# A change to a kernel

A Trainium2 kernel in Tile for eight cores. Each change is traced through the code before it is run; then its result is given, and at the end why.

## The inputs

From the reference program:

~~~python
kernel_name = 'mk_recurrent_d1_jaxref_r4_187eda'
~~~

The reference program's inputs, by name, type and shape, before any split over the cores:

~~~text
L0_attn_x: bfloat16 [2, 2048, 512]
L0_attn_norm_w: bfloat16 [512]
L0_attn_norm_b: bfloat16 [512]
L0_attn_x_proj_w: bfloat16 [256, 512]
L0_attn_dt_proj_w: bfloat16 [512, 128]
L0_attn_dt_proj_b: bfloat16 [512]
L0_attn_A_log: bfloat16 [512, 64]
L0_attn_D_param: bfloat16 [512]
L0_attn_out_proj_w: bfloat16 [512, 512]
L0_ffn_wa: bfloat16 [512, 16]
L0_ffn_rg: bfloat16 [16, 512, 256]
L0_ffn_rgb: bfloat16 [16, 256]
L0_ffn_rw1: bfloat16 [16, 512, 256]
L0_ffn_rb1: bfloat16 [16, 256]
L0_ffn_rw2: bfloat16 [16, 256, 512]
L0_ffn_rb2: bfloat16 [16, 512]
L0_ffn_sg: bfloat16 [2, 512, 256]
L0_ffn_sgb: bfloat16 [2, 256]
L0_ffn_sw1: bfloat16 [2, 512, 256]
L0_ffn_sb1: bfloat16 [2, 256]
L0_ffn_sw2: bfloat16 [2, 256, 512]
L0_ffn_sb2: bfloat16 [2, 512]
~~~

## The kernel

This version passes the check below. Parts that the changes do not touch are left out, as marked.

~~~python
import itertools
from concourse import mybir
import concourse.bass as bass
from concourse.masks import make_identity
from concourse.kernels.custom_comms.mesh import tile_mesh_allgather_device, tile_mesh_alltoall_device
F32 = mybir.dt.float32
BF = mybir.dt.bfloat16
AF = mybir.ActivationFunctionType
ALU = mybir.AluOpType
RG = [list(range(8))]
EPS = 1e-5
NT = 16
NR = 4
ND = 5
E_R, E_S = 16, 2
def input_shard_spec():
    own = ("core_b", "hbm")
    return {
        "L0_attn_dt_proj_w": (own, None),
        "L0_attn_dt_proj_b": (own,),
        "L0_attn_A_log": (own, None),
    }
def kernel(tc, ins, outs):
    nc = tc.nc
    V, A, G, T, S = nc.vector, nc.scalar, nc.gpsimd, nc.tensor, nc.sync
# ... lines 26 to 32 left out
    with tc.sbuf_pool(name="const", bufs=1) as cp, \
         tc.sbuf_pool(name="work", bufs=2) as wp, \
         tc.tile_pool(name="dram", bufs=1, space=bass.MemoryType.DRAM) as dp, \
# ... lines 36 to 38 left out
        def mtile(shape, dtype=F32):
            return psM.tile(shape, dtype, tag="m", name="m")
        xin = {}
        def front_load(i0, n):
            W = n * 128
            xt = wp.tile([128, 2, 512], BF, name="xt")
            xo = wp.tile([128, 2, 128], BF, name="xo")
# ... lines 46 to 54 left out
        xpw = wp.tile([128, 2, 512], BF, name="xpw", tag="big", bufs=1)
        S.dma_start(out=xpw[:], in_=g["attn_x_proj_w"].rearrange("(a p) d -> p a d", p=128))
        xin[0] = front_load(0, 2)
        A.preload_act_table_set("natural_log_exp_and_others")
        ident = cp.tile([128, 128], BF, name="ident")
        make_identity(nc, ident[:])
        ones = cp.tile([1, 128], BF, name="ones")
        V.memset(ones[:], 1.0)
        id3 = cp.tile([128, 192], BF, name="id3")
        V.tensor_copy(id3[:, 0:128], ident[:])
        V.tensor_tensor(id3[:, 128:192], ident[:, 0:64], ident[:, 64:128], op=ALU.add)
        nw = cp.tile([128, 4], BF, name="nw")
        nb = cp.tile([128, 4], BF, name="nb")
        dpar = cp.tile([128, 4], BF, name="dpar")
        for t_, k_ in ((nw, "attn_norm_w"), (nb, "attn_norm_b"), (dpar, "attn_D_param")):
            S.dma_start(out=t_[:], in_=g[k_].rearrange("(k p) -> p k", p=128))
        nwf = cp.tile([128, 4], F32, name="nwf")
        V.tensor_copy(nwf[:], nw[:])
        dparf = cp.tile([128, 4], F32, name="dparf")
        V.tensor_copy(dparf[:], dpar[:])
        wdr = cp.tile([128, 4, 128], BF, name="wdr")
        wB = cp.tile([128, 4, 64], BF, name="wB")
        wCd = cp.tile([128, 4, 2, 64], BF, name="wCd")
        wBd = cp.tile([128, 4, 2, 64], BF, name="wBd")
        wraw = wp.tile([128, 4, 256], BF, name="wraw", tag="xsT", bufs=1)
# ... lines 80 to 92 left out
        bdr = cp.tile([128, 1], F32, name="bdr")
        V.tensor_copy(bdr[:], psb[:, 0:1])
        bBn = cp.tile([128, 1], F32, name="bBn")
        bCn = cp.tile([128, 1], F32, name="bCn")
        bBbc = cp.tile([1, 64], BF, name="bBbc")
# ... lines 98 to 107 left out
        wown = cp.tile([128, 128], BF, name="wown")
        bown = cp.tile([128, 128], BF, name="bown")
        wob = wp.tile([128, 2, 128], BF, name="wob", bufs=1)
        dtb = cp.tile([1, 128], BF, name="dtb")
        S.dma_start(out=wob[:, 0, :], in_=g["attn_norm_w"][bass.ds(qoff, 128)].partition_broadcast(128))
        S.dma_start(out=wob[:, 1, :], in_=g["attn_norm_b"][bass.ds(qoff, 128)].partition_broadcast(128))
        def perm(t2):
            return t2.rearrange("p (h s c) -> p s h c", h=2, s=4)
        for t_, k_ in ((wown, 0), (bown, 1)):
            V.tensor_copy(t_[:].rearrange("p (s h c) -> p s h c", s=4, h=2), perm(wob[:, k_, :]))
        S.dma_start(out=dtb[:], in_=g["attn_dt_proj_b"].unsqueeze(0))
        dtw = wp.tile([128, 128], BF, name="dtw", bufs=1)
        S.dma_start(out=dtw[:], in_=g["attn_dt_proj_w"])
        dtwT = cp.tile([128, 128], BF, name="dtwT")
# ... lines 122 to 124 left out
        dtbp = cp.tile([1, 128], BF, name="dtbp")
        V.tensor_copy(dtbp[:].rearrange("p (s h c) -> p s h c", s=4, h=2), perm(dtb[:]))
        al = wp.tile([128, 64], BF, name="al", bufs=1)
        for s_ in range(4):
            S.dma_start(out=al[32 * s_:32 * s_ + 32, :], in_=g["attn_A_log"].rearrange("(h s c) n -> s h c n", h=2, s=4)[s_])
        ae = wp.tile([128, 64], BF, name="ae", bufs=1)
        A.activation(ae[:], al[:], AF.Exp)
        hm = wp.tile([128, 2, 2], F32, name="hm", bufs=1)
        for gh in range(2):
            V.tensor_reduce(hm[:, gh, :], ident[:].rearrange("p (G g h c) -> p g h G c", G=2, g=2, h=2)[:, gh], axis=mybir.AxisListType.XY, op=ALU.add)
        Ast = cp.tile([128, 2, 128], BF, name="Ast")
        for gh in range(2):
            for h in range(2):
                V.tensor_scalar(Ast[:, gh, 64 * h:64 * h + 64], ae[:], hm[:, gh, h:h + 1], -1.0, op0=ALU.mult, op1=ALU.mult)
        selq = cp.tile([64, 2, 128], BF, name="selq")
# ... lines 140 to 142 left out
        onec = cp.tile([64, 1], BF, name="onec")
        V.memset(onec[:], 1.0)
        bdD = [dp.tile([2, 64 * 4160], BF, name=f"bdD{i}") for i in range(ND)]
        XD = [dp.tile([3, 8, 17408], BF, name=f"XD{i}") for i in range(ND)]
        bcD = [dp.tile([128, 64], BF, name=f"bcD{i}") for i in range(8)]
        zt = wp.tile([128, 512], BF, name="zt", bufs=1)
        G.memset(zt[:], 0.0)
        def zero_fill(i):
            for e in range(3):
                S.dma_start(out=XD[i][e, :, 0:16384].rearrange("g (p f) -> p g f", p=32),
                            in_=zt[0:32].unsqueeze(1).to_broadcast([32, 8, 512]))
            for h in range(2):
                S.dma_start(out=bdD[i][h, 0:64 * 4096].rearrange("(p a f) -> p a f", p=64, a=8),
                            in_=zt[0:64].unsqueeze(1).to_broadcast([64, 8, 512]))
        NB = 8
        Cw = [[cp.tile([128, 64, 32], BF, name=f"Cw{i}_{o}") for o in range(2)] for i in range(1)]
        B2s = cp.tile([128, NB, 128], BF, name="B2s")
# ... lines 160 to 163 left out
        Hb = [cp.tile([128, 2 + 4096], BF, name=f"H{i}") for i in range(2)]
        p1 = cp.tile([128, 4096], BF, name="p1")
        for i in range(2):
            G.memset(Hb[i][:, 0:2], 0.0)
        carry0 = cp.tile([128, 2, 16], BF, name="carry0")
        V.memset(carry0[:], 0.0)
        def rstd(var, n, both, nm):
            v1 = wp.tile([128, n], F32, name=nm + "v1")
            V.tensor_scalar(v1[:], var, EPS, None, op0=ALU.add)
            if both:
                rv = wp.tile([128, n], F32, name=nm + "rv")
                V.reciprocal(rv[:], v1[:])
                V.tensor_tensor(rv[:], rv[:], var, op=ALU.mult)
                V.scalar_tensor_tensor(v1[:], rv[:], EPS, v1[:], op0=ALU.add, op1=ALU.mult)
            ln = wp.tile([128, n], F32, name=nm + "ln")
            A.activation(ln[:], v1[:], AF.Ln)
            r = wp.tile([128, n], F32, name=nm + "r")
            A.activation(r[:], ln[:], AF.Exp, scale=-0.5)
            return r
        fr = {}
        def front(i0, n):
            xt, xo = xin.pop(i0) if i0 in xin else front_load(i0, n)
            W = n * 128
            st = wp.tile([128, 4, 6], F32, name="st")
            mv = wp.tile([128, 4, 2], F32, name="mv")
            for j in range(n):
                V.bn_stats(st[:, j, :], xt[:, j, :])
                V.bn_aggr(mv[:, j, :], st[:, j, :])
            yield
            r = rstd(mv[:, 0:n, 1], n, True, "f")
            yield
            xs = xt
            xso = wp.tile([128, 2, 128], BF, name="xso")
            for j in range(n):
                V.tensor_scalar(xs[:, j, :], xt[:, j, :], mv[:, j, 0:1], r[:, j:j + 1], op0=ALU.subtract, op1=ALU.mult)
                V.tensor_scalar(xso[:, j, :].rearrange("p (s h c) -> p s h c", s=4, h=2), perm(xo[:, j, :]), mv[:, j, 0:1], r[:, j:j + 1], op0=ALU.subtract, op1=ALU.mult)
                yield
            xsT = wp.tile([128, 4, 256], BF, name="xsT", bufs=1)
            ps = mtile([128, 4, 256], BF)
            for j in range(n):
                for k in range(4):
                    T.transpose(ps[:, k, j * 128:(j + 1) * 128], xs[:, j, k * 128:(k + 1) * 128], ident[:])
            A.activation(xsT[:, :, 0:W], ps[:, :, 0:W], AF.Copy)
            if i0 >= 2 and i0 + n < NT:
                xin[i0 + n] = front_load(i0 + n, 2)
            yield
            ps = mtile([128, 2, 256])
            Bn = wp.tile([128, 2, 64], BF, name="Bn", bufs=3)
            drT = wp.tile([128, 256], BF, name="drT", bufs=1)
# ... lines 213 to 220 left out
            G.tensor_tensor(xso[:, 0:n, :], xso[:, 0:n, :], wown[:].unsqueeze(1).to_broadcast([128, n, 128]), op=ALU.mult)
            G.tensor_tensor(xso[:, 0:n, :], xso[:, 0:n, :], bown[:].unsqueeze(1).to_broadcast([128, n, 128]), op=ALU.add)
            ps = mtile([128, 256])
            for k in range(4):
                T.matmul(ps[:, 0:W], wCd[:, k, :, :].rearrange("p h n -> p (h n)"), xsT[:, k, 0:W], start=(k == 0), stop=(k == 3))
            Cn = wp.tile([128, 256], BF, name="Cn", bufs=3)
# ... lines 227 to 229 left out
            for j in range(n):
                for k in range(4):
                    for h in range(2):
                        T.matmul(psq[64 * h:64 * h + 64, j, :], xsT[:, k, j * 128 + 64:j * 128 + 128], wB[:, k, :], start=(k == 0), stop=False)
                for h in range(2):
                    T.matmul(psq[64 * h:64 * h + 64, j, :], ones[:, 0:64], bBbc[:], start=False, stop=True)
            b0 = i0 % NB
            for h in range(2):
# ... lines 238 to 240 left out
            for j in range(n):
                T.matmul(psz[:, j, :], drT[:, j * 128:(j + 1) * 128], dtwT[:], start=True, stop=False)
                T.matmul(psz[:, j, :], ones[:], dtbp[:], start=False, stop=True)
            rz = wp.tile([128, 2, 128], F32, name="rz", bufs=1)
            A.activation(rz[:, 0:n, :], psz[:, 0:n, :], AF.Relu)
            nz = wp.tile([128, 2, 128], F32, name="nz", bufs=1)
            A.activation(nz[:, 0:n, :], psz[:, 0:n, :], AF.Abs)
            bcp = wp.tile([64, 2, 64], BF, name="bcp", bufs=1)
# ... lines 249 to 255 left out
            qs = wp.tile([64, 2], F32, name="qs", bufs=4)
# ... lines 257 to 259 left out
            dt = wp.tile([128, 2, 128], BF, name="dt", bufs=1)
            V.tensor_tensor(dt[:, 0:n, :], rz[:, 0:n, :], nz[:, 0:n, :], op=ALU.add)
            dtx = wp.tile([128, 2, 128], BF, name="dtx", bufs=4)
# ... lines 263 to 268 left out
            dtD = wp.tile([128, 2, 256], BF, name="dtD")
# ... lines 270 to 285 left out
        def fl(t4):
            return t4[:].rearrange("p G c t -> p (G c) t")
        def mine(k):
            return fr[k // 2], 16 * (k % 2)
        def load_X(i):
            X = wp.tile([128, 3, 1024], BF, name="X", bufs=2)
            for e in range(3):
                S.dma_start(out=X[:, e, :], in_=XD[i % ND][e, :, 0:16384].rearrange("g (c f) -> g c f", c=16))
            return X
        def load(i, X=None):
            X = X or load_X(i)
            bd = wp.tile([128, 64, 64], BF, name="bd", bufs=2)
            for h in range(2):
                S.dma_start(out=bd[64 * h:64 * h + 64].rearrange("p t c -> p (t c)"), in_=bdD[i % ND][h, 0:64 * 4096].rearrange("(p f) -> p f", p=64))
            bd_t[i] = bd, X
        def pre_u1(k):
            i, gh = k // 2, k % 2
            bc = wp.tile([128, 2, 16, 64], BF, name="bc")
            src = bcD[i % 8][:].rearrange("(G r) t -> G r t", G=2)
            for h in range(2):
                r0 = 32 * gh + 16 * h
                S.dma_start(out=bc[64 * h:64 * h + 64].rearrange("p G c t -> p G (c t)"),
                            in_=src[:, r0:r0 + 16, :].rearrange("G r t -> G (r t)").partition_broadcast(64))
            hst.setdefault(k, {})["bc"] = bc
        def do_u1(k):
            qs, Bn, Cn, j, B2, dtx = fr[k // 2]
            bc = hst[k].pop("bc")
            u1 = wp.tile([128, 2, 16, 64], BF, name="u1", bufs=2)
            (V if k < 2 else G).tensor_tensor(fl(u1), fl(bc), Bn[:, j, :].unsqueeze(1).to_broadcast([128, 32, 64]), op=ALU.mult)
            hst.setdefault(k, {})["u1"] = u1
        def expo(k, e, jb):
            i, gh = k // 2, k % 2
            if jb == 0:
                hst.setdefault(k, {})[e] = wp.tile([128, 2, 16, 64], BF, name=f"E{e}", bufs=(2, 1, 2)[e])
            Eo = hst[k][e]
            X = bd_t[i][1]
            pa = psA.tile([128, 2, 512], F32, name="pa")
            for Gi in range(2):
                r0 = 64 * Gi
                T.matmul(pa[:, Gi, :], Ast[r0:r0 + 64, gh, :], X[r0:r0 + 64, e, jb * 512:(jb + 1) * 512], start=True, stop=True)
            A.activation(Eo[:, :, jb * 8:jb * 8 + 8, :].rearrange("p G c t -> p G (c t)"), pa[:], AF.Exp)
        def mmul(k):
            d = hst[k]
            V.tensor_tensor(fl(d["u1"]), fl(d[1]), fl(d["u1"]), op=ALU.mult)
            d["m"] = d["u1"]
        def mcorr(k):
            d = hst[k]
            corr = wp.tile([128, 2, 16], BF, name="corr")
            if k >= 2:
                o0 = 1 + (k % 2) * 2048
                d["cin"] = Hb[(k // 2 - 1) % 2][:, o0:o0 + 2048].rearrange("p (G c t) -> p G c t", G=2, c=16)[:, :, :, 63]
            else:
                d["cin"] = carry0[:]
            V.tensor_tensor(corr[:], d[2][:, :, :, 0], d["cin"], op=ALU.mult)
            V.memset(d[2][:, :, :, 0], 0.0)
            d["corr"] = corr
        def pvm(k, b8):
            d = hst[k]
            i, gh = k // 2, k % 2
            Gi, jb = b8 // 2, b8 % 2
            js = slice(jb * 8, jb * 8 + 8)
            cb = Gi * 32 + gh * 16 + jb * 8
            pv = psV.tile([128, 8, 64], F32, name="pv")
            T.matmul(pv[:], fr[i][4], bd_t[i][0][:, :, cb:cb + 8].rearrange("p t c -> p c t"), start=True, stop=False)
            T.matmul(pv[:].rearrange("p c t -> p (c t)"), ident[:], d["m"][:, Gi, js, :].rearrange("p c t -> p (c t)"), start=False, stop=False)
            T.matmul(pv[:, :, 0], ident[:], d["corr"][:, Gi, js], start=False, stop=True)
            d["pv", b8] = pv
        def scan(k, b8):
            d = hst[k]
            Gi, jb = b8 // 2, b8 % 2
            o0 = 1 + (k % 2) * 2048 + b8 * 512
            V.tensor_tensor_scan(Hb[k // 2 % 2][:, o0:o0 + 512],
                                 d[2][:, Gi, jb * 8:jb * 8 + 8, :].rearrange("p c t -> p (c t)"),
                                 d.pop(("pv", b8))[:].rearrange("p c t -> p (c t)"), initial=0.0, op0=ALU.mult, op1=ALU.add)
        def p1f(k):
            d = hst[k]
            H = Hb[k // 2 % 2]
            o0 = (k % 2) * 2048
            pk = p1[:, o0:o0 + 2048]
            V.tensor_tensor(pk, d[0][:].rearrange("p G c t -> p (G c t)"), H[:, o0:o0 + 2048], op=ALU.mult)
            V.tensor_tensor(pk.rearrange("p (G c t) -> p G c t", G=2, c=16)[:, :, :, 0], d[0][:, :, :, 0], d["cin"], op=ALU.mult)
            hst.pop(k)
        def ccopy(i):
            qs, Bn, Cn, j, B2, dtx = fr[i]
            for o in range(2):
                for h in range(2):
                    dst = Cw[0][o][64 * h:64 * h + 64].rearrange("p (a t) m -> p a (t m)", a=4)[:, :, h:h + 15 * 34 + 1:34]
                    G.tensor_copy(dst, Cn[64 * h:64 * h + 64, j * 128 + 64 * o:j * 128 + 64 * o + 64].rearrange("p (a b) -> p a b", a=4))
        cst = {}
        def contract(i, o):
            qs, Bn, Cn, j, B2, dtx = fr[i]
            rd = i // 4
            if o:
                if i % 4 == 0:
                    ysb_t[rd] = wp.tile([128, 8, 64], BF, name="ysb", bufs=4)
                Sq = wp.tile([64, 2, 128], BF, name="Sq")
                V.tensor_scalar(Sq[:], selq[:], qs[:, j:j + 1], None, op0=ALU.mult)
                cst[i] = Sq, mtile([128, 2, 64])
            Sq, py = cst[i]
            def at(base, t):
                return base.rearrange("p (gh G c t) -> p G gh c t", gh=2, G=2, c=16)[:, :, :, :, t]
            src = Hb[i % 2][:, 1:4097] if o else p1[:]
            if not o:
                for h in range(2):
                    T.matmul(py[:, 0, :], Sq[:, h, :], dtx[0:64, j, :].rearrange("p (s h c) -> p h s c", s=4, h=2)[:, h],
                             start=(h == 0), stop=False, skip_group_check=True)
            for b in range(16):
                for a in range(4):
                    t = a * 16 + b
                    T.matmul(py[32 * a:32 * a + 32, o, :], Cw[0][o][:, t, :], at(src, t),
                             start=(b == 0 and o == 1), stop=(b == 15), skip_group_check=True)
            if not o:
                A.activation(ysb_t[rd][:, 2 * (i % 4):2 * (i % 4) + 2, :], py[:], AF.Copy)
                cst.pop(i)
                if i + 1 < NT:
                    ccopy(i + 1)
        LAST = 2 * NT - 1
        def cycle(k):
            ct = k > 0 and k % 2 == 0
            i = k // 2 - 1
            nx, nx2 = k < LAST, k + 2 <= LAST
            if nx2:
                pre_u1(k + 2)
            if nx:
                expo(k + 1, 2, 0)
            scan(k, 0)
            fs()
            pvm(k, 2)
            if nx:
                expo(k + 1, 2, 1)
            scan(k, 1)
            if ct:
                contract(i, 1)
            pvm(k, 3)
            bs()
            if nx:
                expo(k + 1, 0, 0)
                mmul(k + 1)
            if nx2:
                do_u1(k + 2)
            fs()
            if nx:
                expo(k + 1, 0, 1)
            scan(k, 2)
            if ct:
                contract(i, 0)
            if nx:
                mcorr(k + 1)
            bs()
            if nx2:
                expo(k + 2, 1, 0)
            if k % 2 and (k + 3) // 2 < NT:
                load((k + 3) // 2)
            if nx:
                pvm(k + 1, 0)
            scan(k, 3)
            fs()
            if nx2:
                expo(k + 2, 1, 1)
            if nx:
                pvm(k + 1, 1)
            bs()
            p1f(k)
            fs()
            bs()
        xown = cp.tile([128, 4, 512], BF, name="xown")
        xn1 = cp.tile([128, 4, 512], BF, name="xn1")
        xn1T = cp.tile([128, 4, 512], BF, name="xn1T")
        gt = cp.tile([128, 4, 512], BF, name="gt")
        def ffn():
            for rd in range(NR):
                for bb in range(2):
                    S.dma_start(out=xown[64 * bb:64 * bb + 64, rd, :],
                                in_=xf[bass.DynSlice(bb * 2048 + rd * 512 + (pid // 2) * 128 + pid % 2, 64, 2), :])
# ... lines 460 to 462 left out
            st = wp.tile([128, 4, 6], F32, name="st")
            mv = wp.tile([128, 4, 2], F32, name="mv")
            for j in range(4):
                V.bn_stats(st[:, j, :], xown[:, j, :])
                V.bn_aggr(mv[:, j, :], st[:, j, :])
            r = rstd(mv[:, :, 1], 4, False, "o")
            for j in range(4):
                V.tensor_scalar(xn1[:, j, :], xown[:, j, :], mv[:, j, 0:1], r[:, j:j + 1], op0=ALU.subtract, op1=ALU.mult)
                ps = mtile([128, 4, 128], BF)
                for k in range(4):
# ... lines 473 to 475 left out
            for ee in range(0, 16, 4):
                zero_rows(0, 128, (ee,))
                yield
            wa = wp.tile([128, 4, 16], BF, name="wa", bufs=1)
            S.dma_start(out=wa[:], in_=g["ffn_wa"].rearrange("(k p) e -> p k e", p=128))
            psl = mtile([128, 4, 16])
            for j in range(4):
                for k in range(4):
                    T.matmul(psl[:, j, :], xn1T[:, k, j * 128:(j + 1) * 128], wa[:, k, :], start=(k == 0), stop=(k == 3))
            aff = wp.tile([128, 4, 16], F32, name="aff", bufs=1)
            A.activation(aff[:], psl[:], AF.Exp, scale=-1.0)
            V.tensor_scalar(aff[:], aff[:], 1.0, None, op0=ALU.add)
            V.reciprocal(aff[:], aff[:])
            yield
            comb = wp.tile([128, 4, 18], BF, name="comb", bufs=1)
            V.memset(comb[:], 1.0)
            oh = wp.tile([128, 2, 4, 16], BF, name="oh", bufs=1)
            ohs = wp.tile([128, 4, 16], BF, name="ohs", bufs=1)
            for j in range(4):
                m8 = wp.tile([128, 8], F32, name="m8")
                V.max(m8[:], aff[:, j, :])
                ssum = wp.tile([128, 1], F32, name="ssum")
                V.tensor_tensor(ssum[:], m8[:, 0:1], m8[:, 1:2], op=ALU.add)
                V.reciprocal(ssum[:], ssum[:])
                V.tensor_scalar(c12[:, j, :], m8[:, 0:2], ssum[:, 0:1], None, op0=ALU.mult)
                i8 = wp.tile([128, 8], mybir.dt.uint32, name="i8")
                V.max_index(i8[:], m8[:], aff[:, j, :])
                i8f = wp.tile([128, 2], F32, name="i8f")
                V.tensor_copy(i8f[:], i8[:, 0:2])
                for o in range(2):
                    V.tensor_scalar(oh[:, o, j, :], iot[:], i8f[:, o:o + 1], None, op0=ALU.is_equal)
                V.tensor_scalar(comb[:, j, 0:16], oh[:, 0, j, :], c12[:, j, 0:1], None, op0=ALU.mult)
                V.scalar_tensor_tensor(comb[:, j, 0:16], oh[:, 1, j, :], c12[:, j, 1:2], comb[:, j, 0:16], op0=ALU.mult, op1=ALU.add)
                if j % 2:
                    yield
            V.tensor_tensor(ohs[:], oh[:, 0], oh[:, 1], op=ALU.add)
            yield
            psp = mtile([128, 5, 16])
            for j in range(4):
                for jj in range(j + 1):
                    T.matmul(psp[:, j, :], (tri if jj == j else ones128)[:], ohs[:, jj, :], start=(jj == 0), stop=(jj == j))
            for jj in range(4):
                T.matmul(psp[:, 4, :], ones128[:], ohs[:, jj, :], start=(jj == 0), stop=(jj == 3))
            base = wp.tile([128, 5, 16], F32, name="base", bufs=1)
            V.tensor_copy(base[:], psp[:])
            V.tensor_tensor(base[:, 0:4, :], base[:, 0:4, :], iot512[:].unsqueeze(1).to_broadcast([128, 4, 16]), op=ALU.add)
            yield
            dstf = wp.tile([128, 2, 4], F32, name="dstf", bufs=1)
            for o in range(2):
                sel = wp.tile([128, 4, 16], F32, name="sel")
                V.tensor_tensor(sel[:], oh[:, o], base[:, 0:4, :], op=ALU.mult)
                V.tensor_reduce(dstf[:, o, :], sel[:], axis=mybir.AxisListType.X, op=ALU.add)
            V.tensor_copy(dsti[:], dstf[:])
            cntf = wp.tile([128, 1], F32, name="cntf", bufs=1)
# ... lines 530 to 537 left out
            gbr = wp.tile([36, 128], BF, name="gbr", bufs=1)
            b1r = wp.tile([36, 128], BF, name="b1r", bufs=1)
            for t_, dst, rn, sn in ((gbr, gbt, "ffn_rgb", "ffn_sgb"), (b1r, b1t, "ffn_rb1", "ffn_sb1")):
                S.dma_start(out=t_[0:32, :], in_=g[rn].rearrange("e (a f) -> (e a) f", a=2))
                S.dma_start(out=t_[32:36, :], in_=g[sn].rearrange("e (a f) -> (e a) f", a=2))
                ps = mtile([128, 36], BF)
                T.transpose(ps[:], t_[:], ident[0:36, 0:36])
                A.activation(dst[:].rearrange("p e a -> p (e a)"), ps[:], AF.Copy)
            S.dma_start(out=b2[0:16, :], in_=g["ffn_rb2"])
            S.dma_start(out=b2[16:18, :], in_=g["ffn_sb2"])
            for j in range(4):
                yield
                scatter(j)
            yield
        CAP = 512
        def scatter(j):
            for o in range(2):
                G.indirect_dma_start(out=Xd[:, :], out_offset=bass.IndirectOffsetOnAxis(ap=dsti[:, o, j:j + 1], axis=0),
                                     in_=xn1[:, j, :], in_offset=None)
        def zero_rows(lo, n, ees=(0, 4, 8, 12)):
            for ee in ees:
                S.dma_start(out=Xd[ee * CAP:(ee + 4) * CAP, :].rearrange("(e r) d -> r e d", e=4)[lo:lo + n],
                            in_=zt[:].unsqueeze(1).to_broadcast([128, 4, 512]))
        Xd = dp.tile([16 * CAP, 512], BF, name="Xd")
        Od = dp.tile([16 * CAP, 512], BF, name="Od")
        iot = cp.tile([128, 16], F32, name="iot")
        G.iota(iot[:], pattern=[[1, 16]], base=0, channel_multiplier=0, allow_small_or_imprecise_dtypes=True)
        iot512 = cp.tile([128, 16], F32, name="iot512")
        G.iota(iot512[:], pattern=[[CAP, 16]], base=0, channel_multiplier=0, allow_small_or_imprecise_dtypes=True)
        ones128 = cp.tile([128, 128], BF, name="ones128")
        V.memset(ones128[:], 1.0)
        tri = cp.tile([128, 128], BF, name="tri")
        G.affine_select(out=tri[:], in_=ones128[:], pattern=[[1, 128]], compare_op=ALU.is_gt, fill=0.0, base=0, channel_multiplier=-1)
        c12 = cp.tile([128, 4, 2], F32, name="c12")
        dsti = cp.tile([128, 2, 4], mybir.dt.uint32, name="dsti")
        cnti = cp.tile([128, 1], mybir.dt.uint32, name="cnti")
        combT = cp.tile([18, 512], BF, name="combT")
        gbt = cp.tile([128, 18, 2], F32, name="gbt")
        b1t = cp.tile([128, 18, 2], F32, name="b1t")
        b2 = cp.tile([18, 512], BF, name="b2")
        acc = cp.tile([128, 4, 512], F32, name="acc")
        def wload(e):
            rg, r1, ee = (g["ffn_rg"], g["ffn_rw1"], e) if e < 16 else (g["ffn_sg"], g["ffn_sw1"], e - 16)
            wg = wp.tile([128, 4, 256], BF, name="wg")
            w1 = wp.tile([128, 4, 256], BF, name="w1")
            S.dma_start(out=wg[:], in_=rg[ee].rearrange("(k p) f -> p k f", p=128))
            S.dma_start(out=w1[:], in_=r1[ee].rearrange("(k p) f -> p k f", p=128))
            return wg, w1
        def w2load(e, tag="w2"):
            r2, ee = (g["ffn_rw2"], e) if e < 16 else (g["ffn_sw2"], e - 16)
            w2 = wp.tile([128, 2, 512], BF, name="w2", tag=tag, bufs=3 if tag == "w2" else 2)
            S.dma_start(out=w2[:], in_=r2[ee].rearrange("(a p) d -> p a d", p=128))
            return w2
        def xload(e, ch):
            xe = wp.tile([128, 512], BF, name="xe")
            S.dma_start(out=xe[:], in_=Xd[e * CAP + ch * 128:e * CAP + ch * 128 + 128, :])
            return xe
        def pre_routed(e, ws, xe, gp, hp):
            xeT = wp.tile([128, 4, 128], BF, name="xeT")
            ps = mtile([128, 4, 128], BF)
            for k in range(4):
                T.transpose(ps[:, k, :], xe[:, k * 128:(k + 1) * 128], ident[:])
            A.activation(xeT[:], ps[:], AF.Copy)
            yield
            pg = mtile([128, 4, 128])
            for w in range(2):
                for a in range(2):
                    for k in range(4):
                        T.matmul(pg[:, 2 * w + a, :], ws[w][:, k, a * 128:(a + 1) * 128], xeT[:, k, :], start=(k == 0), stop=(k == 3))
            for w, b_, d_ in ((0, gbt, gp), (1, b1t, hp)):
                for a in range(2):
                    A.activation(d_[:, a, :], pg[:, 2 * w + a, :], AF.Identity, bias=b_[:, e, a:a + 1])
            yield
        def pre_shared(e, ws, gp, hp):
            for w_, b_, d_ in ((ws[0], gbt, gp), (ws[1], b1t, hp)):
                for a in range(2):
                    pg = mtile([128, 512])
                    for k in range(4):
                        T.matmul(pg[:], w_[:, k, a * 128:(a + 1) * 128], xn1T[:, k, :], start=(k == 0), stop=(k == 3))
                    A.activation(d_[:, a, :], pg[:], AF.Identity, bias=b_[:, e, a:a + 1])
                    yield
        def out_routed(e, ch, y, w2):
            po = mtile([128, 512])
            for a in range(2):
                T.matmul(po[:], y[:, a, :], w2[:, a, :], start=(a == 0), stop=(a == 1))
            ob = wp.tile([128, 512], BF, name="ob")
            A.activation(ob[:], po[:], AF.Copy)
            S.dma_start(out=Od[e * CAP + ch * 128:e * CAP + ch * 128 + 128, :], in_=ob[:])
            yield
        def moe():
            ws = wload(16)
            for ph in range(2):
                es = [16, 17, 0, 1, 2, 3] if ph == 0 else list(range(4, 16))
                yh = wp.tile([128, 2, 3072], BF, name="yh", tag="big", bufs=1)
                view = {}
                off = 0
                for e in es:
                    n = 1024 if e >= 16 else 256
                    view[e] = [yh[:, q, off:off + n].rearrange("p (a t) -> p a t", a=2) for q in range(2)]
                    off += n
                xe = xe1 if ph else None
                for n_, e in enumerate(es):
                    nxt = es[n_ + 1] if n_ + 1 < len(es) else (4 if ph == 0 else None)
                    wn = wload(nxt) if nxt is not None else None
                    xn = xload(nxt, 0) if nxt is not None and nxt < 16 and n_ + 1 < len(es) else None
                    if e >= 16:
                        yield from pre_shared(e, ws, *view[e])
                    else:
                        yield from pre_routed(e, ws, xe, *view[e])
                    ws, xe = wn, xn
                A.activation(yh[:, 0, :], yh[:, 0, :], AF.Gelu)
                if ph == 1:
                    overflow()
                A.preload_act_table_set("natural_log_exp_and_others")
                tags = ["w2", "w2", "w2", "wg", "w1", "w2"] if ph == 0 else ["w2", "w2", "w2", "wg", "w1", "wg", "w1"] * 2
                ahead = len(tags) - 1 if ph == 0 else 7
                w2q = [w2load(e, t_) for e, t_ in zip(es[:ahead], tags)]
                w2s = []
                for _ in range(3):
                    yield
                ym = iter(es)
                def ymult():
                    e = next(ym, None)
                    if e is not None:
                        V.tensor_tensor(view[e][0], view[e][0], view[e][1], op=ALU.mult)
                ymult()
                yield
                for n_, e in enumerate(es):
                    gp = view[e][0]
                    ymult()
                    w2 = w2q.pop(0)
                    if e >= 16:
                        w2s.append(w2)
                        if e == 17:
                            yield
                            for j in range(4):
                                for hf in range(2):
                                    cs = slice(hf * 256, hf * 256 + 256)
                                    ts = slice(j * 128, j * 128 + 128)
                                    po = mtile([128, 256])
                                    T.matmul(po[:], ident[:], xn1[:, j, cs], start=True, stop=False)
                                    T.matmul(po[:], combT[:, ts], b2[:, cs], start=False, stop=False)
                                    for q in range(2):
                                        for a in range(2):
                                            T.matmul(po[:], view[16 + q][0][:, a, ts], w2s[q][:, a, cs], start=False, stop=(q == 1 and a == 1))
                                    A.activation(acc[:, j, cs], po[:], AF.Copy)
                                    yield
                    else:
                        yield from out_routed(e, 0, gp, w2)
                    if ph == 0:
                        if n_ == 1:
                            w2q.append(w2load(es[5], tags[5]))
                    elif n_ + ahead < len(es):
                        w2q.append(w2load(es[n_ + ahead], tags[n_ + ahead]))
                xe1 = xload(4, 0) if ph == 0 else None
        def overflow():
            cnt = nc.values_load(cnti[0:1, 0:1], min_val=0, max_val=512)
            with tc.If(cnt > 128):
                for ch in range(1, CAP // 128):
                    zero_rows(ch * 128, 128)
                for j in range(4):
                    scatter(j)
                for ch in range(1, CAP // 128):
                    for e in range(16):
                        yo = wp.tile([128, 2, 2, 128], BF, name="yo", bufs=1)
                        for _ in pre_routed(e, wload(e), xload(e, ch), yo[:, 0], yo[:, 1]):
                            pass
                        A.activation(yo[:, 0], yo[:, 0], AF.Gelu)
                        V.tensor_tensor(yo[:, 0], yo[:, 0], yo[:, 1], op=ALU.mult)
                        for _ in out_routed(e, ch, yo[:, 0], w2load(e)):
                            pass
        def ffn_gate():
            gts = []
            def gather(j):
                gs = []
                for o in range(2):
                    gg = wp.tile([128, 512], BF, name=f"gg{o}", tag=("wg", "w1")[o])
                    G.indirect_dma_start(out=gg[:], out_offset=None, in_=Od[:, :],
                                         in_offset=bass.IndirectOffsetOnAxis(ap=dsti[:, o, j:j + 1], axis=0))
                    gs.append(gg)
                gts.append(gs)
            for _ in range(6):
                yield
            gather(0)
            yield
            gather(1)
            for _ in range(5):
                yield
            for j in range(4):
                for o in range(2):
                    V.scalar_tensor_tensor(acc[:, j, :], gts[j][o][:], c12[:, j, o:o + 1], acc[:, j, :], op0=ALU.mult, op1=ALU.add)
                yield
                ex = wp.tile([128, 512], F32, name="ex", bufs=1)
                A.activation(ex[:], acc[:, j, :], AF.Exp, scale=-1.0)
                A.activation(ex[:], ex[:], AF.Ln, bias=1.0)
                A.activation(ex[:], ex[:], AF.Exp, scale=-1.0)
                if j + 2 < 4:
                    gather(j + 2)
                yield
                V.tensor_tensor(gt[:, j, :], acc[:, j, :], ex[:], op=ALU.mult)
                yield
        WoTp = cp.tile([128, 4, 512], BF, name="WoTp")
        WoTD = cp.tile([128, 4, 512], BF, name="WoTD")
        def prep_out():
            wo = wp.tile([128, 4, 512], BF, name="wo", tag="big", bufs=1)
            S.dma_start(out=wo[:], in_=g["attn_out_proj_w"].rearrange("(a p) d -> p a d", p=128))
            for k in range(4):
                ps = mtile([128, 4, 128], BF)
                for a in range(4):
                    T.transpose(ps[:, a, :], wo[:, a, k * 128:(k + 1) * 128], ident[:])
                V.tensor_scalar(WoTD[:, k, :], ps[:].rearrange("p a o -> p (a o)"), dparf[:, k:k + 1], None, op0=ALU.mult)
                yield
            for qp in range(2):
                for h in range(2):
                    ps = mtile([128, 4, 128], BF)
                    for a in range(4):
                        for q2 in range(2):
                            d0 = (2 * qp + q2) * 128 + h * 64
                            T.transpose(ps[64 * q2:64 * q2 + 64, a, :], wo[:, a, d0:d0 + 64], ident[:])
                    V.tensor_copy(WoTp[:, qp * 2 + h, :], ps[:].rearrange("p a o -> p (a o)"))
                    yield
        def xd_part(rd, po):
            for k in range(4):
                T.matmul(po[:], xn1T[:, k, rd * 128:(rd + 1) * 128], WoTD[:, k, :], start=(k == 0), stop=False, skip_group_check=True)
            return po
        def finish(rd):
            ys = ysb_t.pop(rd)
            yr = wp.tile([128, 8, 64], BF, name="yr", bufs=1)
            tile_mesh_alltoall_device(tc, yr[:], ys[:], replica_groups=RG)
            for _ in range(8):
                yield
            if rd == NR - 1:
                po = xd_part(rd, psV.tile([128, 512], F32, name="po", tag="pv"))
            yT = wp.tile([128, 4, 128], BF, name="yT")
# ... lines 772 to 778 left out
            for bb in range(2):
                for qp in range(2):
                    for h in range(2):
                        lhs = yT[:, bb * 2 + qp, :].rearrange("p (t h) -> p h t", h=2)[:, h, :]
                        T.matmul(po[64 * bb:64 * bb + 64, :], lhs, WoTp[:, qp * 2 + h, :], start=False, stop=(qp == 1 and h == 1), skip_group_check=True)
            yield
            sg = wp.tile([128, 512], F32, name="sg", tag="ex", bufs=1)
            V.tensor_tensor(sg[:], po[:], gt[:, rd, :], op=ALU.mult)
            res = wp.tile([128, 512], BF, name="res", bufs=1)
            V.tensor_tensor(res[:], sg[:], xown[:, rd, :], op=ALU.add)
            allr = wp.tile([128, 8, 512], BF, name="allr", tag="big", bufs=1)
            tile_mesh_allgather_device(tc, allr[:], res[:], "R p f -> S p R f", replica_groups=RG)
# ... lines 791 to 794 left out
                S.dma_start(out=out[bb, rd * 512:(rd + 1) * 512, :].rearrange("(tt t o) d -> t tt o d", t=64, o=2),
                            in_=allr[64 * bb:64 * bb + 64].rearrange("p (tt o) d -> p tt o d", o=2))
        def back():
            yield from ffn()
            yield from prep_out()
            yield from moe()
            yield from ffn_gate()
            for rd in range(NR):
                while done[0] < 8 * rd + 8:
                    yield
                yield from finish(rd)
        def fronts():
            for i0 in range(4, NT, 2):
                if i0 < ND:
                    for i in range(i0, min(i0 + 2, ND)):
                        zero_fill(i)
                yield from front(i0, 2)
                while done[0] < 2 * i0 - 8:
                    waiting[0] = True
                    yield
                waiting[0] = False
            waiting[0] = True
            while True:
                yield
        done = [-1]
        waiting = [False]
        fq, bq = fronts(), back()
        def fs():
            next(fq)
            if waiting[0]:
                next(bq, None)
        def bs():
            next(bq, None)
        def need(i):
            while i < NT and i not in fr:
                next(fq)
        f0 = front(0, 2)
        next(f0)
        xin[2] = front_load(2, 2)
        zero_fill(0)
        zero_fill(1)
        while 0 not in fr:
            next(f0)
        X0 = load_X(0)
        pre_u1(0)
        for _ in f0:
# ... lines 841 to 848 left out
        f1 = front(2, 2)
        fq = itertools.chain(f1, fq)
        with tc.manual_schedule(engines={mybir.EngineType.PE, mybir.EngineType.Activation, mybir.EngineType.DVE, mybir.EngineType.SP, mybir.EngineType.Pool}):
            for k, e in ((0, 1), (0, 2), (0, 0), (1, 1)):
                for jb in range(2):
                    expo(k, e, jb)
                    next(fq)
                if e == 2:
                    mmul(0)
                    mcorr(0)
            ccopy(0)
# ... lines 860 to 872 left out
~~~

## The check

Each version is built for the chip and then run in the instruction-level simulator with its race detector on. The run must end, and the outputs must be finite and agree with the reference within bounds. A version can fail by a data race, a semaphore race, a deadlock, NaN or inf, wrong values, a read of memory that it has not written, or a refusal by the build. The simulator fills memory that was never written with NaN and refuses most reads of bytes that still belong to an earlier tile. Tile gives a tile its slot at its first write; tiles of one tag take their slots in the order in which the code first writes them, while other ready work may be reordered; a deadlock over slots is found when the kernel is built.

## Change 1, to the kernel above

~~~diff
--- before.py
+++ after.py
@@ -175,6 +175,7 @@
                 V.reciprocal(rv[:], v1[:])
                 V.tensor_tensor(rv[:], rv[:], var, op=ALU.mult)
                 V.scalar_tensor_tensor(v1[:], rv[:], EPS, v1[:], op0=ALU.add, op1=ALU.mult)
+            yield
             ln = wp.tile([128, n], F32, name=nm + "ln")
             A.activation(ln[:], v1[:], AF.Ln)
             r = wp.tile([128, n], F32, name=nm + "r")
@@ -190,14 +191,14 @@
                 V.bn_stats(st[:, j, :], xt[:, j, :])
                 V.bn_aggr(mv[:, j, :], st[:, j, :])
             yield
-            r = rstd(mv[:, 0:n, 1], n, True, "f")
+            r = yield from rstd(mv[:, 0:n, 1], n, True, "f")
             yield
             xs = xt
             xso = wp.tile([128, 2, 128], BF, name="xso")
             for j in range(n):
                 V.tensor_scalar(xs[:, j, :], xt[:, j, :], mv[:, j, 0:1], r[:, j:j + 1], op0=ALU.subtract, op1=ALU.mult)
                 V.tensor_scalar(xso[:, j, :].rearrange("p (s h c) -> p s h c", s=4, h=2), perm(xo[:, j, :]), mv[:, j, 0:1], r[:, j:j + 1], op0=ALU.subtract, op1=ALU.mult)
-                yield
+            yield
             xsT = wp.tile([128, 4, 256], BF, name="xsT", bufs=1)
             ps = mtile([128, 4, 256], BF)
             for j in range(n):
@@ -407,33 +408,31 @@
             if nx2:
                 pre_u1(k + 2)
             if nx:
-                expo(k + 1, 2, 0)
+                expo(k + 1, 2, 1)
             scan(k, 0)
             fs()
             pvm(k, 2)
             if nx:
-                expo(k + 1, 2, 1)
+                expo(k + 1, 0, 0)
             scan(k, 1)
             if ct:
                 contract(i, 1)
             pvm(k, 3)
             bs()
             if nx:
-                expo(k + 1, 0, 0)
+                expo(k + 1, 0, 1)
                 mmul(k + 1)
             if nx2:
                 do_u1(k + 2)
             fs()
-            if nx:
-                expo(k + 1, 0, 1)
+            if nx2:
+                expo(k + 2, 1, 0)
             scan(k, 2)
             if ct:
                 contract(i, 0)
             if nx:
                 mcorr(k + 1)
             bs()
-            if nx2:
-                expo(k + 2, 1, 0)
             if k % 2 and (k + 3) // 2 < NT:
                 load((k + 3) // 2)
             if nx:
@@ -446,6 +445,8 @@
                 pvm(k + 1, 1)
             bs()
             p1f(k)
+            if nx2:
+                expo(k + 2, 2, 0)
             fs()
             bs()
         xown = cp.tile([128, 4, 512], BF, name="xown")
@@ -453,6 +454,8 @@
         xn1T = cp.tile([128, 4, 512], BF, name="xn1T")
         gt = cp.tile([128, 4, 512], BF, name="gt")
         def ffn():
+            wa = wp.tile([128, 4, 16], BF, name="wa", bufs=1)
+            S.dma_start(out=wa[:], in_=g["ffn_wa"].rearrange("(k p) e -> p k e", p=128))
             for rd in range(NR):
                 for bb in range(2):
                     S.dma_start(out=xown[64 * bb:64 * bb + 64, rd, :],
@@ -465,7 +468,7 @@
             for j in range(4):
                 V.bn_stats(st[:, j, :], xown[:, j, :])
                 V.bn_aggr(mv[:, j, :], st[:, j, :])
-            r = rstd(mv[:, :, 1], 4, False, "o")
+            r = yield from rstd(mv[:, :, 1], 4, False, "o")
             for j in range(4):
                 V.tensor_scalar(xn1[:, j, :], xown[:, j, :], mv[:, j, 0:1], r[:, j:j + 1], op0=ALU.subtract, op1=ALU.mult)
                 ps = mtile([128, 4, 128], BF)
@@ -476,14 +479,14 @@
             for ee in range(0, 16, 4):
                 zero_rows(0, 128, (ee,))
                 yield
-            wa = wp.tile([128, 4, 16], BF, name="wa", bufs=1)
-            S.dma_start(out=wa[:], in_=g["ffn_wa"].rearrange("(k p) e -> p k e", p=128))
             psl = mtile([128, 4, 16])
             for j in range(4):
                 for k in range(4):
                     T.matmul(psl[:, j, :], xn1T[:, k, j * 128:(j + 1) * 128], wa[:, k, :], start=(k == 0), stop=(k == 3))
             aff = wp.tile([128, 4, 16], F32, name="aff", bufs=1)
             A.activation(aff[:], psl[:], AF.Exp, scale=-1.0)
+            yield
+            yield
             V.tensor_scalar(aff[:], aff[:], 1.0, None, op0=ALU.add)
             V.reciprocal(aff[:], aff[:])
             yield
@@ -506,8 +509,7 @@
                     V.tensor_scalar(oh[:, o, j, :], iot[:], i8f[:, o:o + 1], None, op0=ALU.is_equal)
                 V.tensor_scalar(comb[:, j, 0:16], oh[:, 0, j, :], c12[:, j, 0:1], None, op0=ALU.mult)
                 V.scalar_tensor_tensor(comb[:, j, 0:16], oh[:, 1, j, :], c12[:, j, 1:2], comb[:, j, 0:16], op0=ALU.mult, op1=ALU.add)
-                if j % 2:
-                    yield
+                yield
             V.tensor_tensor(ohs[:], oh[:, 0], oh[:, 1], op=ALU.add)
             yield
             psp = mtile([128, 5, 16])
@@ -546,12 +548,14 @@
             S.dma_start(out=b2[0:16, :], in_=g["ffn_rb2"])
             S.dma_start(out=b2[16:18, :], in_=g["ffn_sb2"])
             for j in range(4):
-                yield
-                scatter(j)
-            yield
+                for o in range(2):
+                    yield
+                    scatter(j, (o,))
+            for _ in range(4):
+                yield
         CAP = 512
-        def scatter(j):
-            for o in range(2):
+        def scatter(j, os=(0, 1)):
+            for o in os:
                 G.indirect_dma_start(out=Xd[:, :], out_offset=bass.IndirectOffsetOnAxis(ap=dsti[:, o, j:j + 1], axis=0),
                                      in_=xn1[:, j, :], in_offset=None)
         def zero_rows(lo, n, ees=(0, 4, 8, 12)):
@@ -589,7 +593,7 @@
             S.dma_start(out=w2[:], in_=r2[ee].rearrange("(a p) d -> p a d", p=128))
             return w2
         def xload(e, ch):
-            xe = wp.tile([128, 512], BF, name="xe")
+            xe = wp.tile([128, 512], BF, name="xe", tag=("xe", "ob")[e % 2], bufs=2)
             S.dma_start(out=xe[:], in_=Xd[e * CAP + ch * 128:e * CAP + ch * 128 + 128, :])
             return xe
         def pre_routed(e, ws, xe, gp, hp):
@@ -626,6 +630,7 @@
             yield
         def moe():
             ws = wload(16)
+            xs_done = {4}
             for ph in range(2):
                 es = [16, 17, 0, 1, 2, 3] if ph == 0 else list(range(4, 16))
                 yh = wp.tile([128, 2, 3072], BF, name="yh", tag="big", bufs=1)
@@ -635,16 +640,19 @@
                     n = 1024 if e >= 16 else 256
                     view[e] = [yh[:, q, off:off + n].rearrange("p (a t) -> p a t", a=2) for q in range(2)]
                     off += n
-                xe = xe1 if ph else None
+                xq = xe1 if ph else []
                 for n_, e in enumerate(es):
                     nxt = es[n_ + 1] if n_ + 1 < len(es) else (4 if ph == 0 else None)
+                    for e2 in es[n_ + 1:n_ + 3]:
+                        if e2 < 16 and e2 not in xs_done:
+                            xs_done.add(e2)
+                            xq.append(xload(e2, 0))
                     wn = wload(nxt) if nxt is not None else None
-                    xn = xload(nxt, 0) if nxt is not None and nxt < 16 and n_ + 1 < len(es) else None
                     if e >= 16:
                         yield from pre_shared(e, ws, *view[e])
                     else:
-                        yield from pre_routed(e, ws, xe, *view[e])
-                    ws, xe = wn, xn
+                        yield from pre_routed(e, ws, xq.pop(0), *view[e])
+                    ws = wn
                 A.activation(yh[:, 0, :], yh[:, 0, :], AF.Gelu)
                 if ph == 1:
                     overflow()
@@ -689,7 +697,7 @@
                             w2q.append(w2load(es[5], tags[5]))
                     elif n_ + ahead < len(es):
                         w2q.append(w2load(es[n_ + ahead], tags[n_ + ahead]))
-                xe1 = xload(4, 0) if ph == 0 else None
+                xe1 = [xload(4, 0)] if ph == 0 else None
         def overflow():
             cnt = nc.values_load(cnti[0:1, 0:1], min_val=0, max_val=512)
             with tc.If(cnt > 128):
@@ -708,21 +716,21 @@
                             pass
         def ffn_gate():
             gts = []
-            def gather(j):
+            free = iter([("wg", 2), ("wg", 2), ("w1", 2), ("w1", 2), ("w2", 3), ("w2", 3), ("w2", 3), ("xe", 2)])
+            for _ in range(6):
+                yield
+            for j in range(4):
                 gs = []
                 for o in range(2):
-                    gg = wp.tile([128, 512], BF, name=f"gg{o}", tag=("wg", "w1")[o])
+                    t_, n_ = next(free)
+                    gg = wp.tile([128, 512], BF, name="gg", tag=t_, bufs=n_)
                     G.indirect_dma_start(out=gg[:], out_offset=None, in_=Od[:, :],
                                          in_offset=bass.IndirectOffsetOnAxis(ap=dsti[:, o, j:j + 1], axis=0))
                     gs.append(gg)
+                    yield
                 gts.append(gs)
-            for _ in range(6):
-                yield
-            gather(0)
-            yield
-            gather(1)
-            for _ in range(5):
-                yield
+            yield
+            yield
             for j in range(4):
                 for o in range(2):
                     V.scalar_tensor_tensor(acc[:, j, :], gts[j][o][:], c12[:, j, o:o + 1], acc[:, j, :], op0=ALU.mult, op1=ALU.add)
@@ -731,16 +739,12 @@
                 A.activation(ex[:], acc[:, j, :], AF.Exp, scale=-1.0)
                 A.activation(ex[:], ex[:], AF.Ln, bias=1.0)
                 A.activation(ex[:], ex[:], AF.Exp, scale=-1.0)
-                if j + 2 < 4:
-                    gather(j + 2)
                 yield
                 V.tensor_tensor(gt[:, j, :], acc[:, j, :], ex[:], op=ALU.mult)
                 yield
         WoTp = cp.tile([128, 4, 512], BF, name="WoTp")
         WoTD = cp.tile([128, 4, 512], BF, name="WoTD")
-        def prep_out():
-            wo = wp.tile([128, 4, 512], BF, name="wo", tag="big", bufs=1)
-            S.dma_start(out=wo[:], in_=g["attn_out_proj_w"].rearrange("(a p) d -> p a d", p=128))
+        def prep_out(wo):
             for k in range(4):
                 ps = mtile([128, 4, 128], BF)
                 for a in range(4):
@@ -764,7 +768,7 @@
             ys = ysb_t.pop(rd)
             yr = wp.tile([128, 8, 64], BF, name="yr", bufs=1)
             tile_mesh_alltoall_device(tc, yr[:], ys[:], replica_groups=RG)
-            for _ in range(8):
+            for _ in range(12):
                 yield
             if rd == NR - 1:
                 po = xd_part(rd, psV.tile([128, 512], F32, name="po", tag="pv"))
@@ -795,8 +799,10 @@
                 S.dma_start(out=out[bb, rd * 512:(rd + 1) * 512, :].rearrange("(tt t o) d -> t tt o d", t=64, o=2),
                             in_=allr[64 * bb:64 * bb + 64].rearrange("p (tt o) d -> p tt o d", o=2))
         def back():
+            wo = wp.tile([128, 4, 512], BF, name="wo", tag="big", bufs=1)
+            S.dma_start(out=wo[:], in_=g["attn_out_proj_w"].rearrange("(a p) d -> p a d", p=128))
             yield from ffn()
-            yield from prep_out()
+            yield from prep_out(wo)
             yield from moe()
             yield from ffn_gate()
             for rd in range(NR):
@@ -849,8 +855,8 @@
         f1 = front(2, 2)
         fq = itertools.chain(f1, fq)
         with tc.manual_schedule(engines={mybir.EngineType.PE, mybir.EngineType.Activation, mybir.EngineType.DVE, mybir.EngineType.SP, mybir.EngineType.Pool}):
-            for k, e in ((0, 1), (0, 2), (0, 0), (1, 1)):
-                for jb in range(2):
+            for k, e in ((0, 1), (0, 2), (0, 0), (1, 1), (1, 2)):
+                for jb in range(1 if k and e == 2 else 2):
                     expo(k, e, jb)
                     next(fq)
                 if e == 2:
~~~

### Trace

1. Hunks in order.
- `rstd` gains a bare `yield` before the `Ln` activation, so it becomes a generator. Both printed callers use `yield from`; tiles v1, rv, ln, r.
- `front` yields once after both normalisations instead of once per `j`; tiles xs, xso.
- `cycle` shifts the exponentials earlier: `expo(k + 1, 2, 0)` becomes `expo(k + 2, 2, 0)` after `p1f(k)`, and `expo(k + 2, 1, 0)` moves before `scan(k, 2)`. Tags E0 (2 slots), E1 (1), E2 (2), pa.
- `ffn` loads `wa` first, gains yields, and scatters per `o`.
- `xload` alternates tags xe and ob. `moe` queues loads two ahead in `xq`.
- `ffn_gate` gathers into eight slots of wg, w1, w2, xe.
- `prep_out(wo)` takes a tile now loaded at the start of `back`; tag big, 1 slot.
- `finish` yields 12 times after `tile_mesh_alltoall_device`.
- The prologue list gains `(1, 2)` with one `jb`.

2. `rstd` and `front`. Does the caller get `r`? `return r` inside a generator is the value of `yield from`, so yes. For n = 2 the yields were 1 (stats), 1 (rstd), 2 (normalise); they are now 1, 2, 1. The total before the transposes stays four, so later stages fall on the same `next` calls.

3. E2 in `cycle`. Cycle 0 calls `expo(1, 2, 1)`, which reads `hst[1][2]`; that tile is made by the prologue's `expo(1, 2, 0)`. Cycle 0 ends with `expo(2, 2, 0)`, creating the third E2 after E2(0) and E2(1). The last reader of E2(0) is `scan(0, 3)`, issued earlier in the cycle, so its slot can free. In a middle cycle k = 7, E2(9) takes the slot of E2(7) after `scan(7, 3)`. At k = 30 `nx2` is false (LAST = 31), and E2(31) first half came from cycle 29, second half from cycle 30. Each half is made once.

4. X for the early exponentials. At k = 7, `expo(9, 1, 0)` needs block 4, loaded in cycle 5 by `load((5 + 3) // 2)`. At k = 8 it needs block 5, loaded in cycle 7. Moving ahead of the `load` line in the same odd cycle does not matter, since that load fetches block 5 at k = 7.

5. E1 in `cycle`, one slot. `expo(k + 2, 1, 0)` writes the slot of E1(k+1), whose reader is `mmul(k + 1)`. That call still stands above it in cycle k, before `do_u1`. The steady loop keeps one E1 reader before the next E1 writer. E0(k+1) uses the slot of E0(k-1), last read by `p1f(k-1)`; closed.

6. The prologue, by hand. Trips now: (0,1) with jb 0,1; (0,2) with jb 0,1; (0,0); (1,1); (1,2) with jb 0 only. The unchanged tail reads:
`if e == 2:` / `mmul(0)` / `mcorr(0)`.
Before, only (0,2) had e == 2. Does the new trip (1,2) meet the test as well? It checks `e`, not `k`, so `mmul(0)` and `mcorr(0)` are issued a second time, after (1,1).

7. What the second `mmul(0)` touches. It is `V.tensor_tensor(fl(d["u1"]), fl(d[1]), fl(d["u1"]), op=ALU.mult)` with d = `hst[0]`. Nothing has popped `hst[0]`; `p1f(0)` does that in cycle 0. So `d[1]` is still E1(0). E1 has `bufs=(2, 1, 2)[e]`, that is one slot. Between the two calls, trip (1,1) runs `expo(1, 1, 0)`, whose activation is the first write of E1(1).

8. The order over that slot. E1(1) can only get the slot once E1(0) is released, and E1(0) is released after all its accessors. Its last accessor is now the second `mmul(0)`, which stands after `expo(1, 1, 0)`, `expo(1, 1, 1)`, `expo(1, 2, 0)` and three `next(fq)` calls. The block is under `manual_schedule` for PE, Activation, DVE, SP and Pool, so the instructions keep the written order on those engines. Activation stops at `expo(1, 1, 0)` waiting for DVE to pass the second `mmul(0)`.

9. Can DVE reach it without Activation? The `next` calls are numbers 7, 8 and 9 of `front(2, 2)`. The printed stages put bn statistics, rstd twice, normalise and transposes in 1 to 5. Later stages evacuate PSUM and compute with Activation, for instance `rz` and `nz` by activation followed by `V.tensor_tensor(dt...)`. Lines 213 to 220, 227 to 229 and 249 to 259 are partly left out, so which of them falls before call 9 is not settled. PE in turn fills pa, which only Activation drains. Any DVE instruction there that needs an Activation result issued behind `expo(1, 1, 0)` closes the cycle.

10. If DVE did get through, the values suffer. The first call makes u1 = E1·u1, the second E1·E1·u1. That product enters `pvm(0, b8)` through `d["m"]`, so block 0, half 0 would carry a squared decay. `mcorr(0)` twice is harmless: `cin` is `carry0`, zeros, so `corr` is zero both times, and the memset of column 0 repeats itself.

11. Loads in `moe`. Phase 0 loads in order 0 (xe), 1 (ob), 2 (xe), 3 (ob), each popped in the same order; 4 (xe) is loaded after the loop and is in `xs_done`. Phase 1 at e = 4 loads 5 (ob), 6 (xe); at e = 5 loads 7 (ob). At most two of one tag are live, matching 2 slots. Closed.

12. `ffn_gate`: eight gathers use two wg, two w1, three w2, one xe; the earlier holders were last read in `moe`, which ended before. `Od` was written by `out_routed` there. No tile is taken again before its reader. `wo` on tag big: xpw precedes it, and `yh` comes after `prep_out`; the order of first writes agrees with the order of last reads. `wa` is loaded before its matmul.

13. Weighing. The fault is the second `mmul(0)` from trip (1,2). It reads a one-slot tile after its successor's first write has been put ahead of it. The slot wait against the fixed engine order is met first, while the build schedules; wrong values in the first block would be the outcome only if DVE slips past. The forecast is a deadlock over the E1 slot, found at build.

Verdict before the run: it deadlocks (chance of passing: 4 in 100).

### Result

The version deadlocked.

~~~text
concourse.bass_interp.DeadlockException: Deadlock detected!
Tile E1_571 (needed by I-575, InstActivation from kernel.py::327) is waiting for a slot of tag 'E1' (without tag= or offset=, a tile's tag is its name) of pool 'work' (bufs=1); all of that tag's slots are held by E1_489.
Tile pa_613 (needed by I-614, InstMatmult from kernel.py::326) is waiting for a slot of tag 'pa' (without tag= or offset=, a tile's tag is its name) of pool 'psA' (bufs=2); all of that tag's slots are held by pa_572, pa_585.
Tile u1_684 (needed by I-685, InstTensorTensor from kernel.py::315) is waiting for a slot of tag 'u1' (without tag= or offset=, a tile's tag is its name) of pool 'work' (bufs=2); all of that tag's slots are held by u1_466, u1_468.
If the tiles on a line above must be live at the same time, raise bufs= for their tag or give some of them another tag.
Core 0, ins I-584, InstActivation from kernel.py::228 deadlocked waiting for instruction I-575, InstActivation from kernel.py::327 to start in instruction I-584
Core 0, ins I-588, InstActivation from kernel.py::327 deadlocked waiting for instruction I-584, InstActivation from kernel.py::228 to start in instruction I-588
Core 0, ins I-610, InstActivation from kernel.py::239 deadlocked waiting for instruction I-588, InstActivation from kernel.py::327 to start in instruction I-610
Core 0, ins I-611, InstActivation from kernel.py::239 deadlocked waiting for instruction I-610, InstActivation from kernel.py::239 to start in instruction I-611
Core 0, ins I-615, InstMatmult from kernel.py::326 deadlocked waiting for instruction I-614, InstMatmult from kernel.py::326 to start in instruction I-615
Core 0, ins I-616, InstActivation from kernel.py::327 deadlocked waiting for instruction I-615, InstMatmult from kernel.py::326 to complete in instruction I-616
Core 0, ins I-616, InstActivation from kernel.py::327 deadlocked waiting for instruction I-614, InstMatmult from kernel.py::326 to complete in instruction I-616
[cut]
~~~

## Trying a fix

Steps 6 to 8 found it. E1_489 is block half 0's tile, E1_571 its successor for I-575; the second `mmul(0)` keeps E1_489. I-584 waits behind I-575, while pa_572 and pa_585 keep I-614 from its slot. The guard must also test `k`; the message is cut.

~~~diff
--- before.py
+++ after.py
@@ -860,5 +860,5 @@
                     expo(k, e, jb)
                     next(fq)
-                if e == 2:
+                if (k, e) == (0, 2):
                     mmul(0)
                     mcorr(0)
~~~

Only trip (0, 2) now issues `mmul(0)` and `mcorr(0)`, so E1_489 has its last reader before `expo(1, 1, 0)`, and u1 is multiplied once. The first half of E2(1) stays ahead of cycle 0, which makes the second. The risk lies in what the deadlock hid: the ninth `next(fq)` puts `front(2, 2)` one step earlier, and ffn, moe and the gathers hold shared slots over other yields. The printed counts close, so a pass is expected. Chance of passing: 80 in 100.

The patched version passed the check.

The run confirms the repair: with the guard on (0, 2), the build finishes and the outputs agree with the reference, though the patched version was not run on a chip. The patch cures the fault, adds no order and gives up no part of the change; the early half from `expo(1, 2, 0)` stays. The risk that the forecast named, shared slots under shifted yields, did not show. The run tested the hunks together, so it proves none of them alone.

## Why change 1 failed

The rule that decides the case comes from Tile: a slot is freed only after all accessors of its tile, and `manual_schedule` keeps the written order on the engines it lists. Before the change, the prologue list had one entry with `e == 2`, and it stood ahead of (1, 1), so the last reader of the first E1 tile came before the next E1 tile's first write.

On a chip. The build stops while the instructions are being ordered, so no program exists and nothing reaches a chip.

The trace in hindsight. Steps 6 to 8 decided it, and they hold.

Step 9 left open, on partly left-out lines, whether DVE could reach the second call. The deadlock shows that the build could not get that far; which instruction in those lines closes the cycle is not shown, and is likely one of the kind that step 9 describes.

The squared decay of step 10 was not run. The patched version issues `mmul(0)` once and so does not have it.

To carry over. When an entry is added to a prologue list whose loop body has a guard on one of the fields, run the guard over every entry. For each repeated call, check whether it changes a value twice, and whether it reads a tile after the first write of a later tile that needs that tile's slot; with one slot that is the very next tile of the tag.
